# A change to a kernel

A Trainium2 kernel in raw Bass. Each change is traced through the code before it is run; then its result is given, and at the end why.

## The inputs

From the reference program:

~~~python
kernel_name = 'mk_audio_tower_d1_tok_audfeat512_r4_67791e'
~~~

The reference program's inputs, by name, type and shape:

~~~text
x: float32 [32, 375, 128]
L0_tok_qkv_w: float32 [128, 384]
L0_tok_qkv_b: float32 [384]
L0_tok_out_w: float32 [128, 128]
L0_tok_out_b: float32 [128]
L0_tok_ffn_w1: float32 [128, 512]
L0_tok_ffn_b1: float32 [512]
L0_tok_ffn_w2: float32 [512, 128]
L0_tok_ffn_b2: float32 [128]
L0_tok_n1_g: float32 [128]
L0_tok_n1_b: float32 [128]
L0_tok_n2_g: float32 [128]
L0_tok_n2_b: float32 [128]
L0_tok_conv_w: float32 [128, 128, 3]
L0_tok_conv_b: float32 [128]
L0_tok_cn_g: float32 [128]
L0_tok_cn_b: float32 [128]
L0_attn_Wq: float32 [64, 128]
L0_attn_Wk: float32 [64, 128]
L0_attn_Wv: float32 [128, 128]
L0_attn_log_lambda: float32 [1]
L0_ffn_Wr: float32 [128, 8]
L0_ffn_br: float32 [8]
L0_ffn_W1: float32 [8, 128, 512]
L0_ffn_b1: float32 [8, 512]
L0_ffn_W2: float32 [8, 512, 128]
L0_ffn_b2: float32 [8, 128]
~~~

## The kernel

This version passes the check below. Parts that the changes do not touch are left out, as marked.

~~~python
from contextlib import ExitStack
import concourse.bass as bass
import numpy as np
from concourse import mybir
ALU = mybir.AluOpType
ACT = mybir.ActivationFunctionType
AX = mybir.AxisListType
F32 = mybir.dt.float32
BF16 = mybir.dt.bfloat16
F32R = mybir.dt.float32r
U32 = mybir.dt.uint32
B, N, C = 32, 375, 128
CF, CK = 7, 20
ORDER = "KM KPM KF KM KMMFM KF KMMM KFM KM KFM KFM K KGMG K Q K M G KMM KK"
H, DK = 8, 16
TOP = max(1, min(int(N * 0.25), N - 1))
S = 96
NE = N + 1
Q_PART = (0, 0, 0, 1, 1, 2)
K_PART = (0, 1, 2, 0, 1, 0)
NC6 = len(Q_PART)
NT, TP = 3, 125
FF = 512
NF = FF // 128
NP = (N + 1) // 2
PT_, PR = 2, 94
D2 = 64
E = 8
VW = DK + 1
VPAD = 7 * VW + S
OW = 8 * (C + DK)
EPS = 1e-5
BIG = 3.0e38
SELF_SLOT = S - 1
K_ID, K_BM, K_TOK, K_ROW, K_M, K_E8, K_END = 0, 128, 896, 900, 1276, 1278, 1286
def later(b):
    return not (isinstance(b, int) and b == 0)
def pipeline(pick=None, split=None, head=None, tail=None, rest=None, experts=None):
    streams = {"P": pick, "Q": split, "G": head, "F": tail, "K": rest, "M": experts}
    for step in ORDER.replace(" ", ""):
        if streams[step]:
            next(streams[step], None)
def all_batches(eng, pick, split, head, tail, rest, experts):
    pipeline(pick(0), split(0), head(0))
    pipeline(pick(1), split(1), head(1), tail(0))
    pipeline(pick(2), split(2), head(2), tail(1), rest(0))
    pipeline(pick(3), split(3), head(3), tail(2), rest(1), experts(0))
    with eng.Fori(2, B - 2) as i:
        pipeline(pick(i + 2), split(i + 2), head(i + 2), tail(i + 1), rest(i), experts(i - 1))
    pipeline(None, None, None, tail(B - 1), rest(B - 2), experts(B - 3))
    pipeline(None, None, None, None, rest(B - 1), experts(B - 2))
    pipeline(None, None, None, None, None, experts(B - 1))
def no_steps(b):
    return iter(())
def shape_constants():
    k = np.zeros((128, K_END), np.float32)
    p = np.arange(128)
    k[:, K_ID:K_ID + 128] = np.eye(128)
    k[:, K_BM:K_BM + 768] = (p[:, None] // DK == np.arange(768)[None] // S)
    k[:, K_TOK:K_TOK + 3] = p[:, None] + TP * np.arange(3)[None]
    k[:, K_ROW:K_ROW + NE] = np.arange(NE)[None]
    k[:, K_M] = p == SELF_SLOT
    k[:, K_M + 1] = p != SELF_SLOT
    k[:, K_E8:K_E8 + 8] = np.arange(8)[None]
    return k
def audio_tower(nc, a, out):
    with ExitStack() as ctx:
        def sb(name, shape, dt=F32):
            return ctx.enter_context(nc.sbuf_tensor(name, shape, dt))
        def sem(name):
            return ctx.enter_context(nc.semaphore(name))
        idx_dram = nc.dram_tensor("top_idx_scratch", [2 * 128, S], F32, kind="Internal").ap()
        part_dram = nc.dram_tensor("qk_parts_scratch", [B, 6, C, NE], BF16, kind="Internal").ap()
        gate_dram = nc.dram_tensor("gate_scratch", [B, E * NP], F32, kind="Internal").ap()
        max_dram = nc.dram_tensor("top_max_scratch", [3, 2 * 128, S], BF16, kind="Internal").ap()
# ... lines 76 to 91 left out
        wv2 = sb("wv2", [128, C])
        lam = sb("lam", [128, 4])
        euler = sb("euler", [128, 1])
        wr = sb("wr", [128, E])
# ... lines 96 to 132 left out
        qrow = sb("qrow", [128, NT, C])
        q_hi = sb("q_hi", [128, NT, C], F32R)
        q_lo = sb("q_lo", [128, NT, C], F32R)
        v = sb("v", [128, NT, VPAD + 1])
        pick = sb("pick", [128, NT, H * S], F32R)
        place = sb("place", [S, H, NE], F32R)
        qsel = sb("qsel", [128, H * S])
        ex = sb("ex", [128, NT, H * S])
        rden = sb("rden", [S, H])
        onorm = sb("onorm", [S, H, DK])
        vmw = sb("vmw", [S, H, DK])
        on_all = sb("on_all", [S, H, DK])
        self_row = sb("self_row", [S, C])
        opad = [sb(f"opad{u}", [S, OW], F32R) for u in range(2)]
        attnT = sb("attnT", [128, N])
        r1 = sb("r1", [128, NT, C])
        st = [sb(f"st{u}", [128, NT, 6]) for u in range(2)]
        mv = [sb(f"mv{u}", [128, NT, 2]) for u in range(2)]
        veps = [sb(f"veps{u}", [128, NT]) for u in range(2)]
        rstd = [sb(f"rstd{u}", [128, NT]) for u in range(2)]
        xn = sb("xn", [128, NT, C])
        x1T = sb("x1T", [128, N])
        hT = sb("hT", [128, NF, N])
        yT = sb("yT", [128, N])
        xn2 = sb("xn2", [128, NT, C])
        x2p = sb("x2p", [128, N + 2])
        cp = sb("cp", [128, N + 2])
        mx = sb("mx", [128, NP])
        emn = sb("emn", [128, NP])
        el = sb("el", [128, NP])
        xn3 = sb("xn3", [128, PT_, C])
        hrow = sb("hrow", [128, PT_, C])
        hn = sb("hn", [128, PT_, C])
        hnT = sb("hnT", [128, NP])
        qa = sb("qa", [128, NP])
        ka = sb("ka", [128, NP])
        kk = sb("kk", [128, NP])
        v2 = sb("v2", [128, PT_, C])
        d2 = sb("d2", [128, PT_, NP])
        dmin = sb("dmin", [128, PT_])
        dbias = sb("dbias", [128, PT_])
        e2 = sb("e2", [128, PT_, NP])
        rs2 = sb("rs2", [128, PT_])
        rr2 = sb("rr2", [128, PT_])
        e2T = sb("e2T", [128, PT_, NP])
        h2 = sb("h2", [128, PT_, C])
        xn4 = sb("xn4", [128, PT_, C])
        lg = sb("lg", [128, PT_, E])
        m8 = sb("m8", [128, PT_, 8])
        i8 = sb("i8", [128, PT_, 8], U32)
        i8f = sb("i8f", [128, PT_, 8])
        nm1 = sb("nm1", [128, PT_])
        elg = sb("elg", [128, PT_, E])
        e12 = sb("e12", [128, PT_, 2])
        rse = sb("rse", [128, PT_])
        rre = sb("rre", [128, PT_])
        p12 = sb("p12", [128, PT_, 2])
        h2nT = sb("h2nT", [128, NP])
        gate = sb("gate", [128, PT_, E])
        gateB = sb("gateB", [128, PT_, E])
        gateA = sb("gateA", [128, PT_, E])
        gateT = sb("gateT", [E, NP])
        h2nT_m = sb("h2nT_m", [128, NP])
        h2_m = sb("h2_m", [128, PT_, C])
        moeT = sb("moeT", [128, NP])
        unused = sb("unused", [128, 2])
        mh = [sb(f"mh{u}", [128, NF, NP]) for u in range(2)]
        ostage = sb("ostage", [128, PT_, C])
        ps = ctx.enter_context(nc.psum_tensor("ps", [128, 8, 512], F32))
        s_w0 = sem("s_weights_of_phase_A_loaded")
        s_w = sem("s_weights_loaded")
        s_set = sem("s_constants_set")
        s_lam = sem("s_lambda")
        s_alone = sem("s_carries_a_wait")
        s_e = sem("s_euler")
        A = {n: sem("A_" + n) for n in (
            "x_loaded x_turned xT k_proj kT_ready q_proj qT_ready mean_ready kc_ready q1 q2 k1 k2 qrem krem q3 k3 "
            "q_out k_out stacked0 stacked1 scores maxed".split())}
        T = {n: sem("T_" + n) for n in "turned rows idx_ready idx_turned idx_col stored chain".split()}
        names = ("x_loaded idx_loaded nm_loaded x_turned xT k_proj kT kTc qv_proj q_rows q_hi q_lo v_rows pick place gathered qsel "
                 "s0 s1 s2 e0 e1 e2 av vmean on scattered attnT oproj xb aggr1 rstd1 xn1 x1_turned x1T "
                 "f0 f1 f2 f3 g0 g1 g2 g3 ffn2 yT y_turned aggr2 rstd2 xn2 x2_turned x2T conv cp mx emn el "
                 "el_turned aggr3 rstd3 hrow aggr4 rstd4 hn hn_turned hnT qk_proj v2_proj qa ka v2 dist dclip e2x e2_turned e2T "
                 "av2 h2 aggr5 rstd5 xn4 h2n_turned h2nT router lg elg gate gate_turned gateT bias2 gate_out gates0 gates1 h2_kept h2_held moeT out_turned "
                 "r1 kmean veps1 veps2 veps3 veps4 veps5 h2nT_m out_ready out_stored").split()
        Bs = {n: sem("B_" + n) for n in names}
        m_h = [sem("M_hidden01"), sem("M_hidden23")]
        m_relu = sem("M_relu")
        m_y = sem("M_y")
        m_gated = sem("M_gated")
        chain_f = sem("dve_chain_attention")
        chain_k = sem("dve_chain_rest")
        loads = [
            (kc[:], a["consts"]), (wqkv[:], a["qkv_w"]), (bqkT[:], a["qk_bT"]),
            (lam[:, 0:1], a["log_lambda"].to_broadcast([128, 1])),
            (bqv_bc[:, 0:C], a["qkv_b"][:, 0:C].to_broadcast([128, C])),
            (bqv_bc[:, C:2 * C], a["qkv_b"][:, 2 * C:3 * C].to_broadcast([128, C])),
            (wo[:], a["out_w"]), (bo_bc[:], a["out_b"].to_broadcast([128, C])),
            (w1[:], a["ffn_w1"]), (b1[:], a["ffn_b1"]),
            (w2[:], a["ffn_w2"].rearrange("(f p) c -> p f c", p=128)), (vecs[:], a["vecs"]),
            (cw[:], a["conv_w"]),
            (cng_bc[:], a["cn_g"].to_broadcast([128, C])), (cnb_bc[:], a["cn_b"].to_broadcast([128, C])),
            (wqq[:, 0:D2], a["WqT"]), (wqq[:, D2:], a["WqT"]), (wkk[:, 0:D2], a["WkT"]), (wkk[:, D2:], a["WkT"]),
            (wv2[:], a["WvT"]),
            (wr[:], a["Wr"]), (br_bc[:], a["br"].to_broadcast([128, E])),
            (mw1[:], a["W1"].rearrange("e p f -> p e f")), (mb1[:], a["mb1"]),
            (mw2[:], a["W2"].rearrange("e (f p) c -> p e f c", p=128)), (mb2[:], a["b2"]),
        ]
        EARLY = 4
        NSET = 14
        xd = a["x"].rearrange("b (t p) c -> b p t c", p=TP)
        od = out.rearrange("b (t p) c -> b p t c", p=PR)
        block = ctx.enter_context(nc.Block())
        @block.sync
        def _(sp):
            for dst, src in loads[:EARLY]:
                sp.dma_start(dst, src).then_inc(s_w0, 16)
            def x_load(b):
                if later(b):
                    sp.wait_ge(A["x_turned"], b)
                    sp.sem_inc(s_alone, 1)
                sp.dma_start(xa[0:TP], xd[bass.ds(b, 1)].rearrange("b p t c -> (b p) t c")).then_inc(A["x_loaded"], 16)
            def parts_out(b):
                for u, n in ((0, "q"), (1, "k")):
                    sp.wait_ge(A[n + "3"], b + 1)
                    sp.sem_inc(s_alone, 1)
                    sp.dma_start(part_dram[bass.ds(b, 1), 3 * u:3 * u + 3].rearrange("b k p n -> p (b k) n"),
                                 parts[u][:]).then_inc(A[n + "_out"], 16)
            def stack_in(b, u):
                if not isinstance(b, int) or b >= 2:
                    sp.wait_ge(A["scores"], 8 * (b - 1))
                    sp.sem_inc(s_alone, 1)
                sp.wait_ge(A["q_out"], 16 * (b + 1))
                sp.wait_ge(A["k_out"], 16 * (b + 1))
                sp.sem_inc(s_alone, 1)
                for stack, which, base in ((qstack, Q_PART, 0), (kstack, K_PART, 3)):
                    for c in range(NC6):
                        sp.dma_start(stack[u][DK * c:DK * c + DK],
                                     part_dram[bass.ds(b, 1), base + which[c]].rearrange("b (h d) n -> (b d) h n", d=DK)
                                     ).then_inc(A[f"stacked{u}"], 16)
# ... lines 273 to 303 left out
            def batch_loads(i):
                if later(i):
                    sp.wait_ge(s_set, NSET)
                    sp.wait_ge(Bs["pick"], i)
                sp.dma_start(idx_bc[0:TP], idx_flat[bass.ds(i, 1)].to_broadcast([TP, H * S])).then_inc(Bs["idx_loaded"], 16)
                if later(i):
                    sp.wait_ge(s_set, NSET)
# ... lines 311 to 317 left out
            def gates_move(i):
# ... lines 319 to 323 left out
                for half in range(2):
# ... lines 325 to 327 left out
                    sp.dma_start(gate_bc[:, 4 * half:4 * half + 4].rearrange("p e n -> p (e n)"),
                                 gate_dram[bass.ds(i, 1), 4 * half * NP:4 * (half + 1) * NP].to_broadcast([128, 4 * NP])
                                 ).then_inc(Bs[f"gates{half}"], 16)
            batch_loads(0)
# ... lines 332 to 338 left out
            gates_move(B - 1)
            sp.wait_ge(Bs["out_stored"], 16 * B)
        @block.tensor
        def _(pe):
# ... lines 343 to 359 left out
            def a_scores(b, u, ahead=None):
                pe.wait_ge(A[f"stacked{u}"], 16 * NC6 * (b - u + 2))
                for n in range(H):
                    if later(b) or n >= 2:
                        pe.wait_ge(A["maxed"], 8 * b + n - 1)
                    for t in range(NT):
                        last = mm(ps[0:TP, 3 * (n % 2) + t, 0:N], qstack[u][:, n, TP * t:TP * t + TP],
                                  kstack[u][:, n, 0:N], start=True, stop=True)
                    last.then_inc(A["scores"], 1)
                    if ahead and n in (0, 1, 2):
                        next(ahead)
# ... lines 371 to 398 left out
            W = Bs
            def head(b):
# ... lines 401 to 407 left out
                if later(b):
                    pe.wait_ge(W["r1"], b)
                pe.wait_ge(W["xT"], b + 1)
                mm(ps[:, 2, 0:N], wqkv[:, C:2 * C], xT[:], start=True, stop=True).then_inc(W["k_proj"], 1)
# ... lines 412 to 465 left out
            def rest(i):
# ... lines 467 to 480 left out
                for f in range(NF):
                    pe.wait_ge(W[f"g{max(f, 2)}"], i + 1)
                    last = mm(ps[:, 4, 0:N], w2[:, f, :], hT[:, f, :], start=(f == 0), stop=(f == NF - 1))
                last.then_inc(W["ffn2"], 1)
# ... lines 485 to 519 left out
                for t in range(PT_):
                    o = ps[0:PR, 4, NP * t:NP * t + NP]
                    mm(o, qa[:, PR * t:PR * t + PR], ka[:], start=True, stop=False)
                    last = mm(o, ones_f[D2:128, :], kk[D2:128, :], start=False, stop=True)
                last.then_inc(W["dist"], 1)
                yield
                pe.wait_ge(W["e2x"], i + 1)
# ... lines 527 to 555 left out
            def turn_out(b):
                pe.wait_ge(W["moeT"], b + 1)
                for t in range(PT_):
                    last = tr(ps[0:PR, 5, 256 + C * t:256 + C * t + C], moeT[:, PR * t:PR * t + PR], ident)
                last.then_inc(W["out_turned"], 1)
            def experts(b):
                def hidden(e):
                    if e == 0:
                        pe.wait_ge(W["h2nT_m"], b + 1)
                    for half in range(2):
                        if later(b) or e:
                            pe.wait_ge(m_relu, NF * (E * b + e) - 2 * (1 - half))
                        for k in range(2):
                            f = 2 * half + k
                            last = mm(ps[:, 6 + half, 256 * k:256 * k + NP], mw1[:, e, 128 * f:128 * f + 128], h2nT_m[:],
                                      start=True, stop=True)
                        last.then_inc(m_h[half], 1)
                def down(e):
                    if e == 0:
                        pe.wait_ge(W["gateT"], b + 1)
                        if later(b):
                            pe.wait_ge(W["out_ready"], b)
                        mm(ps[:, 5, 0:NP], mb2[:], gateT[:], start=True, stop=False).then_inc(W["bias2"], 1)
                    pe.wait_ge(m_gated, E * b + e + 1)
                    for f in range(NF):
                        last = mm(ps[:, 5, 0:NP], mw2[:, e, f, :], mh[e % 2][:, f, :],
                                  start=False, stop=(e == E - 1 and f == NF - 1))
                    last.then_inc(m_y, 1)
# ... lines 584 to 596 left out
        def _(act):
# ... lines 598 to 600 left out
            def a_evac(b):
# ... lines 602 to 606 left out
                if later(b):
                    act.wait_ge(A["kc_ready"], b)
                fn(kTa[:], ps[:, 6, 0:N], ACT.Identity, bias=bqkT[:, 1:2], accum_out=ksum[:, 0:1]).then_inc(A["kT_ready"], 1)
                act.wait_ge(A["q_proj"], b + 1)
                if later(b):
                    act.wait_ge(A["qrem"], b)
                    act.wait_ge(A["q_out"], 16 * b)
                fn(qTa[:], ps[:, 7, 0:N], ACT.Identity, bias=bqkT[:, 0:1])
                fn(parts[0][:, 0, 0:N], ps[:, 7, 0:N], ACT.Identity, bias=bqkT[:, 0:1]).then_inc(A["qT_ready"], 1)
                act.wait_ge(A["mean_ready"], b + 1)
                if later(b):
                    act.wait_ge(A["krem"], b)
                    act.wait_ge(A["k_out"], 16 * b)
                fn(kca[:], kTa[:], ACT.Identity, bias=ksum[:, 1:2])
                fn(parts[1][:, 0, 0:N], kTa[:], ACT.Identity, bias=ksum[:, 1:2]).then_inc(A["kc_ready"], 1)
                for u, n in ((0, "q"), (1, "k")):
                    act.wait_ge(A[n + "rem"], b + 1)
# ... lines 624 to 628 left out
            W = Bs
            def table_ahead(k, f):
                fn(unused[:, k:k + 1], kc[:, K_ID:K_ID + 1], f)
            def q_split(b):
                act.wait_ge(W["q_rows"], b + 1)
                fn(q_hi[0:TP], qrow[0:TP], ACT.Copy).then_inc(W["q_hi"], 1)
                yield
            def head(b):
                act.wait_ge(W["x_turned"], b + 1)
                fn(xT[:], ps[:, 2, 0:N], ACT.Copy).then_inc(W["xT"], 1)
                yield
                act.wait_ge(W["k_proj"], b + 1)
                fn(kT[:], ps[:, 2, 0:N], ACT.Identity, bias=bqkT[:, 1:2], accum_out=ksum_b[:, 0:1]).then_inc(W["kT"], 1)
                yield
            def tail(b):
                for t in range(NT):
                    act.wait_ge(W[f"s{t}"], b + 1)
                    fn(ex[0:TP, t, :].rearrange("p (a s) -> p a s", a=2), ps[0:TP, 0:2, 0:384],
                       ACT.Exp, scale=1.0 / float(np.sqrt(DK))).then_inc(W[f"e{t}"], 1)
                    yield
                yield
                act.wait_ge(W["scattered"], b + 1)
                fn(attnT[:], ps[:, 2, 0:N], ACT.Copy).then_inc(W["attnT"], 1)
                yield
            def rest(i):
                act.wait_ge(W["x1_turned"], i + 1)
                fn(x1T[:], ps[:, 3, 0:N], ACT.Identity, bias=vecs[:, 2:3], scale=vecs[:, 1:2]).then_inc(W["x1T"], 1)
                yield
                for f in range(NF):
                    act.wait_ge(W[f"f{f}"], i + 1)
                    fn(hT[:, f, :], ps[:, 4 - f % 2, 0:N], ACT.Gelu, bias=b1[:, f:f + 1]).then_inc(W[f"g{f}"], 1)
                    if f % 2:
                        yield
                table_ahead(1, ACT.Exp)
                yield
                yield
                act.wait_ge(W["x2_turned"], i + 1)
                fn(x2p[:, 1:N + 1], ps[:, 4, 0:N], ACT.Identity, bias=vecs[:, 4:5], scale=vecs[:, 3:4])
                fn(x2p[:, 0:1], ps[:, 4, N - 1:N], ACT.Identity, bias=vecs[:, 4:5], scale=vecs[:, 3:4])
                fn(x2p[:, N + 1:N + 2], ps[:, 4, 0:1], ACT.Identity, bias=vecs[:, 4:5], scale=vecs[:, 3:4]).then_inc(W["x2T"], 1)
                yield
                act.wait_ge(W["conv"], i + 1)
                fn(cp[:, 1:N + 1], ps[:, 3, 0:N], ACT.Identity, bias=vecs[:, 5:6]).then_inc(W["cp"], 1)
                act.wait_ge(W["mx"], i + 1)
                fn(emn[:], el[:], ACT.Exp).then_inc(W["emn"], 1)
                yield
                yield
                act.wait_ge(W["hn_turned"], i + 1)
                fn(hnT[:], ps[:, 3, 0:NP], ACT.Copy).then_inc(W["hnT"], 1)
                yield
                act.wait_ge(W["qk_proj"], i + 1)
                fn(qa[0:D2, :], ps[0:D2, 4, 0:NP], ACT.Copy)
                fn(qa[D2:128, :], ps[D2:128, 4, 0:NP], ACT.Square).then_inc(W["qa"], 1)
                fn(ka[0:D2, :], ps[0:D2, 4, 256:256 + NP], ACT.Copy, scale=-2.0)
                fn(kk[D2:128, :], ps[D2:128, 4, 256:256 + NP], ACT.Square).then_inc(W["ka"], 1)
                act.wait_ge(W["v2_proj"], i + 1)
                fn(v2[0:PR], ps[0:PR, 3, 0:256].rearrange("p (t c) -> p t c", t=PT_), ACT.Copy).then_inc(W["v2"], 1)
                yield
                act.wait_ge(W["dclip"], i + 1)
                for t in range(PT_):
                    last = fn(e2[0:PR, t, :], d2[0:PR, t, :], ACT.Exp, scale=lam[0:PR, 3:4], bias=dbias[0:PR, t:t + 1],
                              accum_out=rs2[0:PR, t:t + 1])
                last.then_inc(W["e2x"], 1)
                yield
                act.wait_ge(W["e2_turned"], i + 1)
                fn(e2T[0:PR].rearrange("p m n -> p (m n)"), ps[0:PR, 3, 0:PT_ * NP], ACT.Copy).then_inc(W["e2T"], 1)
                yield
                yield
                act.wait_ge(W["h2n_turned"], i + 1)
                if later(i):
                    act.wait_ge(W["h2nT_m"], i)
                fn(h2nT[:], ps[:, 3, 0:NP], ACT.Copy).then_inc(W["h2nT"], 1)
                yield
                act.wait_ge(W["lg"], i + 1)
                for t in range(PT_):
                    last = fn(elg[0:PR, t, :], lg[0:PR, t, :], ACT.Exp, bias=nm1[0:PR, t:t + 1], accum_out=rse[0:PR, t:t + 1])
                    last = fn(e12[0:PR, t, :], m8[0:PR, t, 0:2], ACT.Exp, bias=nm1[0:PR, t:t + 1])
                last.then_inc(W["elg"], 1)
                yield
                table_ahead(0, ACT.Gelu)
                act.wait_ge(W["gate_turned"], i + 1)
                if later(i):
                    act.wait_ge(W["bias2"], i)
                    act.wait_ge(W["gate_out"], 16 * i)
                fn(gateT[:], ps[0:E, 3, 0:NP], ACT.Copy).then_inc(W["gateT"], 1)
                yield
            def store(b):
                act.wait_ge(W["out_ready"], b + 1)
                act.dma_start(od[bass.ds(b, 1)].rearrange("b p t c -> (b p) t c"), ostage[0:PR]).then_inc(W["out_stored"], 16)
            def experts(b):
                def relu(e):
                    if e >= 2:
                        act.wait_ge(m_y, E * b + e - 1)
                    for f in range(NF):
                        if f % 2 == 0:
                            act.wait_ge(m_h[f // 2], E * b + e + 1)
                        fn(mh[e % 2][:, f, :], ps[:, 6 + f // 2, 256 * (f % 2):256 * (f % 2) + NP], ACT.Relu,
                           bias=mb1[:, NF * e + f:NF * e + f + 1]).then_inc(m_relu, 1)
                relu(0)
                if later(b):
                    store(b - 1)
                yield
                for e in range(E):
                    if e + 1 < E:
                        relu(e + 1)
                        yield
                    yield
                act.wait_ge(m_y, E * (b + 1))
                if later(b):
                    act.wait_ge(W["out_turned"], b)
                fn(moeT[:], ps[:, 5, 0:NP], ACT.Copy).then_inc(W["moeT"], 1)
                yield
            all_batches(act, no_steps, q_split, head, tail, rest, experts)
            store(B - 1)
        @block.gpsimd
        def _(pool):
            g = nc.gpsimd
            g.memset(mean_w[:], 1.0 / N).then_inc(s_set, 1)
            g.memset(ones_bf[:], 1.0).then_inc(s_set, 1)
            g.memset(ones_f[:], 1.0).then_inc(s_set, 1)
            g.memset(mhalf[:], -0.5).then_inc(s_set, 1)
            for u in range(2):
                g.memset(parts[u][:], 0.0).then_inc(s_set, 1)
            g.memset(negmax[:], 0.0).then_inc(s_set, 1)
            g.memset(opad[0][:].bitcast(F32), 0.0).then_inc(s_set, 1)
            g.memset(opad[1][:].bitcast(F32), 0.0).then_inc(s_set, 1)
            g.memset(cp[:], -BIG).then_inc(s_set, 1)
            g.memset(ka[:], 1.0).then_inc(s_set, 1)
            g.memset(v[:], 0.0).then_inc(s_set, 1)
# ... lines 758 to 763 left out
            pool.wait_ge(s_e, 1)
            g.tensor_tensor(lam[:, 1:2], euler[:], lam[:, 0:1], ALU.pow).then_inc(s_lam, 1)
            def split(b):
                for u, n, whole, ready in ((0, "q", qTa, "qT_ready"), (1, "k", kca, "kc_ready")):
                    pool.wait_ge(A[ready], b + 1)
                    if later(b):
                        pool.wait_ge(A[n + "3"], b)
                    g.tensor_tensor(rem[u][:], whole[:], parts[u][:, 0, 0:N], ALU.subtract).then_inc(A[n + "rem"], 1)
                for u, n in ((0, "q"), (1, "k")):
                    pool.wait_ge(A[n + "2"], b + 1)
                    g.tensor_tensor(parts[u][:, 2, 0:N], rem[u][:], parts[u][:, 1, 0:N], ALU.subtract).then_inc(A[n + "3"], 1)
            split(0)
            with pool.Fori(1, B) as b:
                split(b)
            def root(k, u, b, rows, nt):
                pool.wait_ge(Bs[f"veps{k}"], b + 1)
                g.tensor_tensor(rstd[u][0:rows, 0:nt], veps[u][0:rows, 0:nt], mhalf[0:rows, 0:nt], ALU.pow).then_inc(Bs[f"rstd{k}"], 1)
            def q_split(b):
                pool.wait_ge(Bs["q_hi"], b + 1)
                g.tensor_tensor(q_lo[0:TP].rearrange("p t c -> p (t c)"), qrow[0:TP].rearrange("p t c -> p (t c)"),
                                q_hi[0:TP].bitcast(F32).rearrange("p t c -> p (t c)"), ALU.subtract).then_inc(Bs["q_lo"], 1)
                yield
            def tail(b):
                for _ in range(5):
                    yield
                root(1, 0, b, TP, NT)
                yield
            def rest(i):
                for slot in range(ORDER.count("K")):
# ... lines 793 to 799 left out
                    if slot == 17:
# ... lines 801 to 804 left out
                        pool.sem_inc(s_alone, 1)
                        g.tensor_copy(h2nT_m[:], h2nT[:]).then_inc(Bs["h2nT_m"], 1)
                    yield
            def experts(b):
                def weigh(e):
                    pool.wait_ge(m_relu, NF * (E * b + e + 1))
                    if e % 4 == 0:
                        pool.wait_ge(Bs[f"gates{e // 4}"], 16 * (b + 1))
                    g.tensor_tensor(mh[e % 2][:], mh[e % 2][:], gate_bc[:, e, None, :].to_broadcast([128, NF, NP]),
                                    ALU.mult).then_inc(m_gated, 1)
                weigh(0)
                yield
# ... lines 817 to 823 left out
        def _(dve):
# ... lines 825 to 827 left out
            def setup(ins):
                cnt[0] += 1
                ins.then_inc(T["chain"], 1)
                dve.wait_ge(T["chain"], cnt[0])
            dve.wait_ge(s_lam, 1)
            setup(vv.tensor_scalar(lam[:, 1:2], lam[:, 1:2], 0.001, None, ALU.max))
            setup(vv.tensor_tensor(lam[:, 2:3], lam[:, 1:2], lam[:, 1:2], ALU.mult))
            setup(vv.tensor_scalar(lam[:, 1:2], lam[:, 2:3], 2.0, None, ALU.mult))
            setup(vv.reciprocal(lam[:, 2:3], lam[:, 1:2]))
            vv.tensor_scalar(lam[:, 3:4], lam[:, 2:3], -1.0, None, ALU.mult).then_inc(s_set, 1)
            dve.wait_ge(s_set, NSET)
            def a_batch(b):
                dve.wait_ge(A["kT_ready"], b + 1)
                vv.tensor_scalar(ksum[:, 1:2], ksum[:, 0:1], -1.0 / N, None, ALU.mult).then_inc(A["mean_ready"], 1)
            def a_max(b, ahead=None):
                for n in range(H):
                    if ahead is not None and n == 4:
                        a_batch(ahead)
                    dve.wait_ge(A["scores"], 8 * b + n + 1)
                    vv.tensor_reduce(maxes[0:TP, :, bass.ds(H * b + n, 1)].rearrange("p t k -> p (t k)"),
                                     ps[0:TP, 3 * (n % 2):3 * (n % 2) + 3, 0:N], AX.X, ALU.max).then_inc(A["maxed"], 1)
            a_batch(0)
            a_batch(1)
# ... lines 851 to 855 left out
            for gr in range(2):
# ... lines 857 to 863 left out
                for r in range(S // 8):
                    t8 = top_v[:, 8 * r:8 * r + 8]
                    setup(vv.max(t8, src[:]))
                    setup(vv.max_index(top_i[:, 8 * r:8 * r + 8], t8, src[:]))
                    if r < S // 8 - 1:
# ... lines 869 to 873 left out
                setup(vv.memset(top_v[:, TOP:S], 0.0))
                setup(vv.tensor_scalar(top_r[:], top_v[:], -1.0, None, ALU.mult))
                setup(vv.tensor_copy(top_p[0][:], top_r[:]))
                setup(vv.tensor_tensor(top_v[:], top_r[:], top_p[0][:], ALU.subtract))
                setup(vv.tensor_copy(top_p[1][:], top_v[:]))
                setup(vv.tensor_tensor(top_r[:], top_v[:], top_p[1][:], ALU.subtract))
                vv.tensor_copy(top_p[2][:], top_r[:]).then_inc(T["idx_ready"], 1)
                if gr == 0:
# ... lines 882 to 887 left out
            W = Bs
            def chained(b, sem_, per):
                k = [0]
                def link(ins, alone=False):
                    k[0] += 1
                    ins.then_inc(sem_, 1)
                    dve.wait_ge(sem_, b * per + k[0])
                    if alone:
                        dve.sem_inc(s_alone, 1)
                return link, k
            def moments(b, link, u, src, rows, nt, n):
                for t in range(nt):
                    last = vv.bn_stats(st[u][0:rows, t, :], src(t))
                link(last, alone=True)
                for t in range(nt):
                    last = vv.bn_aggr(mv[u][0:rows, t, :], st[u][0:rows, t, :])
                last.then_inc(W[f"aggr{n}"], 1)
                dve.wait_ge(W[f"aggr{n}"], b + 1)
                vv.tensor_scalar(veps[u][0:rows, 0:nt], mv[u][0:rows, 0:nt, 1], EPS, None, ALU.add).then_inc(W[f"veps{n}"], 1)
            def norm(b, link, u, src, dst, rows, nt, n):
                moments(b, link, u, src, rows, nt, n)
                dve.wait_ge(W[f"rstd{n}"], b + 1)
                for t in range(nt):
                    last = vv.tensor_scalar(dst(t), src(t), mv[u][0:rows, t, 0:1], rstd[u][0:rows, t:t + 1],
                                            ALU.subtract, ALU.mult)
                return last
            def row_picks(b):
                dve.wait_ge(W["idx_loaded"], 16 * (b + 1))
                if later(b):
                    dve.wait_ge(W["gathered"], b)
                for t in range(NT):
                    last = vv.tensor_scalar(pick[0:TP, t, :], idx_bc[0:TP, :], kc[0:TP, K_TOK + t:K_TOK + t + 1], None, ALU.is_equal)
                last.then_inc(W["pick"], 1)
                yield
            def head(b):
                yield
                dve.wait_ge(W["qv_proj"], b + 1)
                qv = ps[0:TP, 0:2, :].rearrange("p a c -> p (a c)")[:, 0:256 * NT].rearrange("p (t c) -> p t c", t=NT)
                vv.tensor_tensor(qrow[0:TP], qv[:, :, 0:C], bqv_bc[0:TP, None, 0:C].to_broadcast([TP, NT, C]), ALU.add).then_inc(W["q_rows"], 1)
                for t in range(NT):
                    last = vv.tensor_tensor(v[0:TP, t, 0:H * VW].rearrange("p (h c) -> p h c", c=VW)[:, :, 0:DK],
                                            qv[:, t, C:2 * C].rearrange("p (h c) -> p h c", c=DK),
                                            bqv_bc[0:TP, C:2 * C].rearrange("p (h c) -> p h c", c=DK), ALU.add)
                last.then_inc(W["v_rows"], 1)
                dve.wait_ge(W["kT"], b + 1)
                vv.tensor_scalar(ksum_b[:, 1:2], ksum_b[:, 0:1], -1.0 / N, None, ALU.mult).then_inc(W["kmean"], 1)
                dve.wait_ge(W["kmean"], b + 1)
                vv.tensor_scalar(kTc[:], kT[:], ksum_b[:, 1:2], None, ALU.add).then_inc(W["kTc"], 1)
                yield
                dve.wait_ge(W["gathered"], b + 1)
                vv.tensor_tensor(qsel[:].rearrange("p (a s) -> p a s", a=2), ps[:, 0:2, 0:384],
                                 kc[:, K_BM:K_BM + 768].rearrange("p (a s) -> p a s", a=2), ALU.mult).then_inc(W["qsel"], 1)
                dve.wait_ge(W["x_loaded"], 16 * (b + 1))
                vv.tensor_tensor(xb[0:TP], x[0:TP], bo_bc[0:TP, None, :].to_broadcast([TP, NT, C]), ALU.add).then_inc(W["xb"], 1)
                yield
            def tail(b):
                link, k = chained(b, chain_f, CF)
                dve.wait_ge(W["vmean"], b + 1)
                vm = ps[0:S, 2, 0:H * VW].rearrange("p (h c) -> p h c", c=VW)[:, :, 0:DK]
                if later(b):
                    dve.wait_ge(W["scattered"], b)
                vv.tensor_scalar(vmw[:], vm, kc[0:S, K_M + 1:K_M + 2], None, ALU.mult)
                link(vv.tensor_scalar(self_row[:].rearrange("p (h c) -> p h c", c=DK), vm, kc[0:S, K_M:K_M + 1], None, ALU.mult))
                link(vv.tensor_copy(opad[0][:, 0:C], self_row[:]))
                vv.tensor_tensor(opad[1][:, 0:C], self_row[:], opad[0][:, 0:C].bitcast(F32), ALU.subtract)
                yield
                vv.tensor_scalar(place[:, 0, :], kc[0:S, K_ROW:K_ROW + NE], idx_col[:, bass.ds(H * b, 1)],
                                 kc[0:S, K_M:K_M + 1], ALU.is_equal, ALU.max)
                for h in range(1, 4):
                    vv.tensor_scalar(place[:, h, :], kc[0:S, K_ROW:K_ROW + NE], idx_col[:, bass.ds(H * b + h, 1)],
# ... lines 958 to 967 left out
                for half in range(2):
                    last = vv.tensor_tensor(onorm[:, 4 * half:4 * half + 4, :], av[:, half, :, 0:DK],
                                            rden[:, 4 * half:4 * half + 4, None].to_broadcast([S, 4, DK]), ALU.mult)
                link(last)
                link(vv.tensor_tensor(on_all[:], onorm[:], vmw[:], ALU.subtract))
                hi, lo = (o[:].rearrange("p (h c) -> p h c", c=C + DK)[:, :, 0:DK] for o in opad)
                link(vv.tensor_copy(hi, on_all[:]))
                vv.tensor_tensor(lo, on_all[:], hi.bitcast(F32), ALU.subtract).then_inc(W["on"], 1)
                yield
                yield
                dve.wait_ge(W["oproj"], b + 1)
                dve.wait_ge(W["xb"], b + 1)
                vv.tensor_tensor(r1[0:TP].rearrange("p t c -> p (t c)"), ps[0:TP, 0, 0:NT * C],
                                 xb[0:TP].rearrange("p t c -> p (t c)"), ALU.add).then_inc(W["r1"], 1)
                dve.wait_ge(W["r1"], b + 1)
                if later(b):
                    dve.wait_ge(W["x1_turned"], b)
                norm(b, link, 0, lambda t: r1[0:TP, t, :], lambda t: xn[0:TP, t, :], TP, NT, 1).then_inc(W["xn1"], 1)
                assert k[0] == CF, ("CF", k[0])
                yield
            def rest(i):
                link, k = chained(i, chain_k, CK)
                yield
                yield
                yield
                dve.wait_ge(W["ffn2"], i + 1)
                vv.scalar_tensor_tensor(yT[:], ps[:, 4, 0:N], vecs[:, 0:1], x1T[:], ALU.add, ALU.add).then_inc(W["yT"], 1)
                yield
                dve.wait_ge(W["y_turned"], i + 1)
                norm(i, link, 1, lambda t: ps[0:TP, 3, C * t:C * t + C], lambda t: xn2[0:TP, t, :], TP, NT, 2).then_inc(W["xn2"], 1)
                yield
                yield
                dve.wait_ge(W["cp"], i + 1)
                link(vv.tensor_tensor(mx[:], cp[:, 0:2 * NP:2], cp[:, 1:2 * NP:2], ALU.max))
                link(vv.tensor_tensor(mx[:], mx[:], cp[:, 2:2 * NP + 1:2], ALU.max))
                vv.tensor_scalar(el[:], mx[:], 0.0, None, ALU.min).then_inc(W["mx"], 1)
                dve.wait_ge(W["emn"], i + 1)
                link(vv.tensor_scalar(emn[:], emn[:], -1.0, None, ALU.add))
                vv.scalar_tensor_tensor(el[:], mx[:], 0.0, emn[:], ALU.max, ALU.add).then_inc(W["el"], 1)
                yield
                dve.wait_ge(W["el_turned"], i + 1)
                moments(i, link, 1, lambda t: ps[0:PR, 4, C * t:C * t + C], PR, PT_, 3)
                for t in range(PT_):
                    last = vv.scalar_tensor_tensor(xn3[0:PR, t, :], ps[0:PR, 4, C * t:C * t + C], mv[1][0:PR, t, 0:1],
                                                   cng_bc[0:PR, :], ALU.subtract, ALU.mult)
                link(last)
                dve.wait_ge(W["rstd3"], i + 1)
                for t in range(PT_):
                    last = vv.scalar_tensor_tensor(hrow[0:PR, t, :], xn3[0:PR, t, :], rstd[1][0:PR, t:t + 1],
                                                   cnb_bc[0:PR, :], ALU.mult, ALU.add)
                link(last)
                norm(i, link, 1, lambda t: hrow[0:PR, t, :], lambda t: hn[0:PR, t, :], PR, PT_, 4).then_inc(W["hn"], 1)
                yield
                yield
                yield
                dve.wait_ge(W["dist"], i + 1)
                link(vv.tensor_scalar(d2[0:PR].rearrange("p t m -> p (t m)"), ps[0:PR, 4, 0:PT_ * NP], 0.0, None, ALU.max))
                link(vv.tensor_reduce(dmin[0:PR], d2[0:PR], AX.X, ALU.min))
                vv.tensor_scalar(dbias[0:PR], dmin[0:PR], lam[0:PR, 2:3], None, ALU.mult).then_inc(W["dclip"], 1)
                yield
                dve.wait_ge(W["e2x"], i + 1)
                link(vv.reciprocal(rr2[0:PR], rs2[0:PR]))
                yield
                dve.wait_ge(W["av2"], i + 1)
                for t in range(PT_):
                    last = vv.scalar_tensor_tensor(h2[0:PR, t, :], ps[0:PR, 4, C * t:C * t + C], rr2[0:PR, t:t + 1],
                                                   hrow[0:PR, t, :], ALU.mult, ALU.add)
                link(last)
                norm(i, link, 1, lambda t: h2[0:PR, t, :], lambda t: xn4[0:PR, t, :], PR, PT_, 5).then_inc(W["xn4"], 1)
                yield
                yield
                dve.wait_ge(W["router"], i + 1)
                logits = vv.tensor_tensor(lg[0:PR], ps[0:PR, 4, 0:PT_ * E].rearrange("p (t e) -> p t e", t=PT_),
                                          br_bc[0:PR, None, :].to_broadcast([PR, PT_, E]), ALU.add)
                link(logits, alone=True)
                for t in range(PT_):
                    last = vv.max(m8[0:PR, t, :], lg[0:PR, t, :])
                link(last)
                vv.tensor_scalar(nm1[0:PR], m8[0:PR, :, 0], -1.0, None, ALU.mult).then_inc(W["lg"], 1)
                for t in range(PT_):
                    last = vv.max_index(i8[0:PR, t, :], m8[0:PR, t, :], lg[0:PR, t, :])
                link(last)
                link(vv.tensor_copy(i8f[0:PR], i8[0:PR]))
                dve.wait_ge(W["elg"], i + 1)
                link(vv.reciprocal(rre[0:PR], rse[0:PR]))
                link(vv.tensor_tensor(p12[0:PR], e12[0:PR], rre[0:PR, :, None].to_broadcast([PR, PT_, 2]), ALU.mult))
                for t in range(PT_):
                    vv.tensor_scalar(gateA[0:PR, t, :], kc[0:PR, K_E8:K_E8 + E], i8f[0:PR, t, 0:1], p12[0:PR, t, 0:1],
                                     ALU.is_equal, ALU.mult)
                    last = vv.tensor_scalar(gateB[0:PR, t, :], kc[0:PR, K_E8:K_E8 + E], i8f[0:PR, t, 1:2], p12[0:PR, t, 1:2],
                                            ALU.is_equal, ALU.mult)
                link(last)
                vv.tensor_tensor(gate[0:PR], gateB[0:PR], gateA[0:PR], ALU.add).then_inc(W["gate"], 1)
                yield
                yield
                yield
                if later(i):
                    dve.wait_ge(W["h2_kept"], i)
                    if not isinstance(i, int) or i >= 2:
                        dve.wait_ge(W["out_stored"], 16 * (i - 1))
                    vv.tensor_copy(ostage[0:PR], h2_m[0:PR]).then_inc(W["h2_held"], 1)
                    dve.wait_ge(W["h2_held"], i)
                vv.tensor_copy(h2_m[0:PR], h2[0:PR]).then_inc(W["h2_kept"], 1)
                assert k[0] == CK, ("CK", k[0])
                yield
            def finish(b):
                dve.wait_ge(W["out_turned"], b + 1)
                dve.wait_ge(W["h2_held"], b + 1)
                vv.tensor_tensor(ostage[0:PR].rearrange("p t c -> p (t c)"), ps[0:PR, 5, 256:256 + PT_ * C],
                                 ostage[0:PR].rearrange("p t c -> p (t c)"), ALU.add).then_inc(W["out_ready"], 1)
            def experts(b):
                if later(b):
                    finish(b - 1)
                yield
            all_batches(dve, row_picks, no_steps, head, tail, rest, experts)
            dve.wait_ge(W["h2_kept"], B)
            dve.wait_ge(W["out_stored"], 16 * (B - 1))
            vv.tensor_copy(ostage[0:PR], h2_m[0:PR]).then_inc(W["h2_held"], 1)
            finish(B - 1)
def kernel(**inputs):
    import numpy as _np
    import concourse.bacc as _bacc
    from concourse import mybir as _mybir
    from concourse.bass_utils import run_bass_kernel_spmd as _run
    w = {k.split("_", 1)[1]: _np.asarray(v) for k, v in inputs.items() if k != "x"}
    tok = {k[4:]: v for k, v in w.items() if k.startswith("tok_")}
    att = {k[5:]: v for k, v in w.items() if k.startswith("attn_")}
    moe = {k[4:]: v for k, v in w.items() if k.startswith("ffn_")}
    laid = {
        "x": _np.asarray(inputs["x"]),
        "consts": shape_constants(),
        "qkv_w": tok["qkv_w"],
        "qkv_b": tok["qkv_b"].reshape(1, -1),
        "qk_bT": tok["qkv_b"][:2 * C].reshape(2, C).T,
        "out_w": tok["out_w"],
        "out_b": tok["out_b"].reshape(1, -1),
        "ffn_w1": tok["ffn_w1"],
# ... lines 1105 to 1123 left out
    for name, value in laid.items():
        value = _np.ascontiguousarray(value)
        arrays[f"in_{name}"] = value
        aps[name] = nc.dram_tensor(f"in_{name}", value.shape, _mybir.dt.from_np(value.dtype), kind="ExternalInput").ap()
    out = nc.dram_tensor("out_0", (B, NP, C), _mybir.dt.float32, kind="ExternalOutput").ap()
# ... lines 1129 to 1132 left out
~~~

## The check

Each version is built for the chip and then run in the instruction-level simulator with its race detector on. The run must end, and the outputs must be finite and agree with the reference within bounds. A version can fail by a data race, a semaphore race, a deadlock, NaN or inf, wrong values, a read of memory that it has not written, or a refusal by the build. The simulator fills memory that was never written with NaN and refuses most reads of bytes that still belong to an earlier tile.

## Change 1, to the kernel above

~~~diff
--- before.py
+++ after.py
@@ -181,9 +181,8 @@
         m8 = sb("m8", [128, PT_, 8])
         i8 = sb("i8", [128, PT_, 8], U32)
         i8f = sb("i8f", [128, PT_, 8])
-        nm1 = sb("nm1", [128, PT_])
-        elg = sb("elg", [128, PT_, E])
-        e12 = sb("e12", [128, PT_, 2])
+        lgd = sb("lgd", [128, PT_, E + 2])
+        elg = sb("elg", [128, PT_, E + 2])
         rse = sb("rse", [128, PT_])
         rre = sb("rre", [128, PT_])
         p12 = sb("p12", [128, PT_, 2])
@@ -214,7 +213,7 @@
                  "f0 f1 f2 f3 g0 g1 g2 g3 ffn2 yT y_turned aggr2 rstd2 xn2 x2_turned x2T conv cp mx emn el "
                  "el_turned aggr3 rstd3 hrow aggr4 rstd4 hn hn_turned hnT qk_proj v2_proj qa ka v2 dist dclip e2x e2_turned e2T "
                  "av2 h2 aggr5 rstd5 xn4 h2n_turned h2nT router lg elg gate gate_turned gateT bias2 gate_out gates0 gates1 h2_kept h2_held moeT out_turned "
-                 "r1 kmean veps1 veps2 veps3 veps4 veps5 h2nT_m out_ready out_stored").split()
+                 "r1 kmean dpos veps1 veps2 veps3 veps4 veps5 h2nT_m out_ready out_stored").split()
         Bs = {n: sem("B_" + n) for n in names}
         m_h = [sem("M_hidden01"), sem("M_hidden23")]
         m_relu = sem("M_relu")
@@ -684,6 +683,9 @@
                 act.wait_ge(W["v2_proj"], i + 1)
                 fn(v2[0:PR], ps[0:PR, 3, 0:256].rearrange("p (t c) -> p t c", t=PT_), ACT.Copy).then_inc(W["v2"], 1)
                 yield
+                act.wait_ge(W["dist"], i + 1)
+                fn(d2[0:PR].rearrange("p t m -> p (t m)"), ps[0:PR, 4, 0:PT_ * NP], ACT.Relu).then_inc(W["dpos"], 1)
+                act.wait_ge(W["dpos"], i + 1)
                 act.wait_ge(W["dclip"], i + 1)
                 for t in range(PT_):
                     last = fn(e2[0:PR, t, :], d2[0:PR, t, :], ACT.Exp, scale=lam[0:PR, 3:4], bias=dbias[0:PR, t:t + 1],
@@ -700,10 +702,7 @@
                 fn(h2nT[:], ps[:, 3, 0:NP], ACT.Copy).then_inc(W["h2nT"], 1)
                 yield
                 act.wait_ge(W["lg"], i + 1)
-                for t in range(PT_):
-                    last = fn(elg[0:PR, t, :], lg[0:PR, t, :], ACT.Exp, bias=nm1[0:PR, t:t + 1], accum_out=rse[0:PR, t:t + 1])
-                    last = fn(e12[0:PR, t, :], m8[0:PR, t, 0:2], ACT.Exp, bias=nm1[0:PR, t:t + 1])
-                last.then_inc(W["elg"], 1)
+                fn(elg[0:PR], lgd[0:PR], ACT.Exp).then_inc(W["elg"], 1)
                 yield
                 table_ahead(0, ACT.Gelu)
                 act.wait_ge(W["gate_turned"], i + 1)
@@ -1021,9 +1020,8 @@
                 yield
                 yield
                 dve.wait_ge(W["dist"], i + 1)
-                link(vv.tensor_scalar(d2[0:PR].rearrange("p t m -> p (t m)"), ps[0:PR, 4, 0:PT_ * NP], 0.0, None, ALU.max))
-                link(vv.tensor_reduce(dmin[0:PR], d2[0:PR], AX.X, ALU.min))
-                vv.tensor_scalar(dbias[0:PR], dmin[0:PR], lam[0:PR, 2:3], None, ALU.mult).then_inc(W["dclip"], 1)
+                link(vv.tensor_reduce(dmin[0:PR], ps[0:PR, 4, 0:PT_ * NP].rearrange("p (t m) -> p t m", t=PT_), AX.X, ALU.min))
+                vv.tensor_scalar(dbias[0:PR], dmin[0:PR], 0.0, lam[0:PR, 2:3], ALU.max, ALU.mult).then_inc(W["dclip"], 1)
                 yield
                 dve.wait_ge(W["e2x"], i + 1)
                 link(vv.reciprocal(rr2[0:PR], rs2[0:PR]))
@@ -1043,14 +1041,17 @@
                 for t in range(PT_):
                     last = vv.max(m8[0:PR, t, :], lg[0:PR, t, :])
                 link(last)
-                vv.tensor_scalar(nm1[0:PR], m8[0:PR, :, 0], -1.0, None, ALU.mult).then_inc(W["lg"], 1)
+                vv.tensor_tensor(lgd[0:PR, :, 0:E], lg[0:PR], m8[0:PR, :, 0:1].to_broadcast([PR, PT_, E]), ALU.subtract)
+                vv.tensor_tensor(lgd[0:PR, :, E:E + 2], m8[0:PR, :, 0:2], m8[0:PR, :, 0:1].to_broadcast([PR, PT_, 2]),
+                                 ALU.subtract).then_inc(W["lg"], 1)
                 for t in range(PT_):
                     last = vv.max_index(i8[0:PR, t, :], m8[0:PR, t, :], lg[0:PR, t, :])
                 link(last)
                 link(vv.tensor_copy(i8f[0:PR], i8[0:PR]))
                 dve.wait_ge(W["elg"], i + 1)
+                link(vv.tensor_reduce(rse[0:PR], elg[0:PR, :, 0:E], AX.X, ALU.add))
                 link(vv.reciprocal(rre[0:PR], rse[0:PR]))
-                link(vv.tensor_tensor(p12[0:PR], e12[0:PR], rre[0:PR, :, None].to_broadcast([PR, PT_, 2]), ALU.mult))
+                link(vv.tensor_tensor(p12[0:PR], elg[0:PR, :, E:E + 2], rre[0:PR, :, None].to_broadcast([PR, PT_, 2]), ALU.mult))
                 for t in range(PT_):
                     vv.tensor_scalar(gateA[0:PR, t, :], kc[0:PR, K_E8:K_E8 + E], i8f[0:PR, t, 0:1], p12[0:PR, t, 0:1],
                                      ALU.is_equal, ALU.mult)
~~~

### Trace

1. The hunks, in order.
 - Buffers: `nm1` and `e12` go. `lgd` [128, 2, 10] is new, and `elg` grows from [128, 2, 8] to [128, 2, 10].
 - Semaphores: `dpos` joins `Bs`.
 - Scalar engine, distance step: waits `dist`, Relu of `ps[0:PR, 4, 0:PT_ * NP]` into `d2`, increments and waits `dpos`, then waits `dclip`.
 - Scalar engine, router step: four Exps become one, `lgd` to `elg`.
 - Vector engine, distance step: the clip into `d2` goes. `dmin` is now reduced straight from PSUM bank 4, and `dbias` does max with 0, then multiply.
 - Vector engine, router step: two subtractions fill `lgd`, `rse` becomes a `tensor_reduce` of `elg`, and `p12` reads `elg[:, :, E:E + 2]`.

2. Space and semaphores. The old three buffers held 2 + 16 + 4 = 22 floats per partition, and the new two hold 20 + 20 = 40. Growth is 72 bytes, so no sum is needed. One semaphore is added. `A` has 23 names, `T` 7 and `Bs` somewhat over 100, so the 256 on the core, of which some are reserved, are not reached.

3. Does the chain count still meet `assert k[0] == CK` with CK = 20? Links in `rest` after the change:
 - moments 2: 1
 - two for `mx`: 3
 - `emn`: 4
 - moments 3: 5
 - `xn3`: 6
 - `hrow`: 7
 - moments 4: 8
 - `dmin`: 9
 - `rr2`: 10
 - `h2`: 11
 - moments 5: 12
 - logits: 13
 - `m8`: 14
 - `max_index`: 15
 - `i8f`: 16
 - `rse`: 17
 - `rre`: 18
 - `p12`: 19
 - gates: 20

 The clip took one away and the `rse` reduction gives one back. Batch 0 ends at 20, batch 16 at 340 and batch 31 at 640, and each wait is `b * per + k[0]`. The assert holds.

4. Values of the distance step. The old `dmin` was min over max(d, 0), and the new value is max(min d, 0). Max with a constant is monotone, so the two agree. `vv.tensor_scalar(dbias[0:PR], dmin[0:PR], 0.0, lam[0:PR, 2:3], ALU.max, ALU.mult)` has one immediate and one pointer. The Trainium skill's page on DVE scalar operands says an immediate is fp32 whatever the other scalar's dtype, so the mix is allowed. `lam[:, 2:3]` comes from the setup chain, finished before `dve.wait_ge(s_set, NSET)`. `dmin` is covered by its link wait.

5. Values of the router step. exp(lg - m8[0]) equals the old Exp with bias `nm1`. Columns 8 and 9 of `lgd` hold m8[0] - m8[0] and m8[1] - m8[0], so `elg[:, :, E:E + 2]` is the old `e12`. The sum takes only `0:E`, so those two columns stay out of `rse`. The result is the same up to rounding.

6. Who writes `lgd` before ACT reads it? Two Vector instructions do, and the second carries `.then_inc(W["lg"], 1)`. The first has no increment, but both are on the strict FIFO Vector queue, and a next Vector op does not start until the pipe empties. They write disjoint columns, and `m8` and `lg` are linked before. ACT waits `W["lg"]` at i + 1: 1 for batch 0, 17 for batch 16, 32 for batch 31. All ten columns are filled.

7. Reuse of `lgd` and `elg`. The next `lgd` write on DVE follows `dve.wait_ge(W["elg"], i + 1)` of the previous batch, so the Exp has finished reading. The next Exp waits for `lg` of the next batch, which comes after the linked `rse` and `p12` reads. Both directions close.

8. `d2` on ACT. The Relu writes it and `act.wait_ge(W["dpos"], i + 1)` stands before the Exp, so the same-engine read after write carries a semaphore. `dpos` has one producer and steps by 1 per batch. `dbias` is covered by `dclip`. The next batch's Relu overwrites `d2` after the Exp that fed `e2x`; PE passes `pe.wait_ge(W["e2x"], i + 1)` before it can make the next `dist`, and ACT waits for that. Ordered.

9. Can this block? DVE waits only `dist` before producing `dclip`. ACT waits `dist`, then its own `dpos`, then `dclip`. PE gives `dist` before `pe.wait_ge(W["e2x"], i + 1)`. No cycle forms.

10. Is every reader finished before bank 4 is reused? PE waits for `e2x` after the distance matmuls. ACT raises it after `dpos` (its Relu done) and after `dclip` (the DVE reduction done). Later parts of PE `rest` are left out, but the printed wait covers both readers.

11. What orders the two bank 4 readers against each other? ACT:
 `act.wait_ge(W["dist"], i + 1)` then `fn(d2[0:PR]..., ps[0:PR, 4, 0:PT_ * NP], ACT.Relu)`.
 DVE:
 `dve.wait_ge(W["dist"], i + 1)` then `link(vv.tensor_reduce(dmin[0:PR], ps[0:PR, 4, 0:PT_ * NP]..., AX.X, ALU.min))`.
 Both are released by the same increment. The ranges are identical: bank 4, partitions 0 to 93, columns 0 to 375 (2 × 188 = 376). ACT waits for `dclip` only after issuing the Relu, and DVE never waits for `dpos`.

12. The width in step 11 is 376 columns: NP = 188 and PT_ = 2. That is 1504 bytes, inside the 2 KiB bank, so neither access leaves it. At batch 0 both gates open at `dist` = 1, at batch 16 at 17, at batch 31 at 32. With both engines idle there, the two reads of some hundreds of cycles overlap.

13. Does a pair of reads matter? As data alone it is harmless. The Trainium skill's PSUM page says two different engines on one bank × quadrant at once raise `PSUM_COLLISION`, ScalarE read with VectorE read included, and that the readers mostly get wrong data. It asks for a guard by bank, not by address. In the old code DVE alone read this bank at this step and ACT took `d2` from SBUF; the change creates the pair in quadrants 0, 1 and 2.

14. Do the printed neighbours have such a pair? ACT's `moeT` read of bank 5 waits `m_y`, which follows `out_ready` through PE, so it is ordered behind `finish`. ACT's `hnT`, `v2` and `e2T` read bank 3 with no DVE read released by the same event. The bank 4 pair is the only unordered one among the changed lines.

15. Weighing. Counts, values, `lgd`, `elg`, `d2` and reuse of bank 4 all close. The one fault is the ACT Relu against the DVE `tensor_reduce` on bank 4, first met in batch 0 and repeated every batch. The remaining doubt is whether a pair of reads counts as a bank conflict in the check. By the hardware rule it does, so the forecast is a PSUM bank conflict.

Verdict before the run: it fails with a data race (chance of passing: 36 in 100).

### Result

The version failed with a data race.

~~~text
PsumBankConflict: PSUM bank conflict (core 0): Activation READ(ps) and the earlier DVE READ(ps) both use PSUM bank 4, partitions 0-31, and nothing orders them: the earlier instruction is DVE instruction #490 and engine Activation is only synchronized with DVE instructions through #489.
Prior Instruction I-3639 : DVE TensorReduce wait:S[B_dist]>=1 out=[dt.float32@dmin_set:[[2, 94], [1, 2]]] in=[dt.float32@ps_set+2048:[[4096, 94], [188, 2], [1, 188]]] op=AluOpType.min axis=AxisListType.X  update:S[dve_chain_rest]++1
Current Instruction I-2288 : ACT Activation wait:S[B_dist]>=1 out=[dt.float32@d2_set:[[376, 94], [1, 376]]] in=[dt.float32@ps_set+2048:[[4096, 94], [1, 376]], 0, 1, 0] func=ActivationFunctionType.Relu  update:S[B_dpos]++1
~~~

## Trying a fix

Step 11 found this: DVE #490, the TensorReduce, and the ACT Relu I-2288 both wait only for B_dist>=1 and read bank 4; ACT is synchronized only through #489. The Relu needs an order behind the reduction, which the existing `dclip` increment supplies.

~~~diff
--- before.py
+++ after.py
@@ -685,7 +685,7 @@
                 yield
                 act.wait_ge(W["dist"], i + 1)
+                act.wait_ge(W["dclip"], i + 1)
                 fn(d2[0:PR].rearrange("p t m -> p (t m)"), ps[0:PR, 4, 0:PT_ * NP], ACT.Relu).then_inc(W["dpos"], 1)
                 act.wait_ge(W["dpos"], i + 1)
-                act.wait_ge(W["dclip"], i + 1)
                 for t in range(PT_):
                     last = fn(e2[0:PR, t, :], d2[0:PR, t, :], ACT.Exp, scale=lam[0:PR, 3:4], bias=dbias[0:PR, t:t + 1],
~~~

`dclip` is raised after the chain wait on the reduction, so the Relu starts only when that bank 4 read is done. DVE needs only `dist` to raise `dclip`, so no cycle forms. The Exp still follows both waits, and `e2x` still releases the bank after both readers. Link and semaphore counts stay the same. The remaining risk is a fault in the router step that the first stop hid; its order closes in the printed lines. Chance of passing: 91 in 100.

The patched version passed the check.

The run confirms that the patched kernel passes with the Relu behind the reduction; it was not run on a chip. The patch cures the fault and keeps the whole change. It gives up the overlap of the Relu with the reduction, and also with the `dbias` step, which the bank alone did not require. The forecast's "DVE needs only `dist`" is false: `link` also waits on `chain_k`, incremented by the reduction itself.

## Why change 1 failed

The deciding rule is on the Trainium skill's PSUM page: two different engines may not access one bank and 32-partition quadrant at once, and two reads count. Before the change only the Vector clip read the distances in PSUM; the Exp took `d2` from SBUF behind `dclip`. A chip is exposed too: where the reads overlap, the page gives `PSUM_COLLISION`, status 1004. How often they would overlap was not run.

The trace in hindsight. Steps 11 to 13 decided it, with the right pair, bank and release.

Step 6 is false in "a next Vector op does not start until the pipe empties": the Vector page adds that an op that is not held starts earlier, and warns that the drain is no visibility fence. Step 9 is false in "DVE waits only `dist`": the reduce's link also makes the Vector engine wait on `chain_k` before `dclip`.

The recount of 20 links, 72 bytes and 1504 bytes holds. The first result settles step 15's doubt: two reads do count as a bank conflict. The patched version keeps the `lgd` and `elg` changes and passes, so the check accepts them. Step 10 rested partly on left-out lines of `rest`; the pass shows no fault there.

To carry over. When a change makes a second engine access a PSUM bank that another engine also uses, check that the two accesses are ordered wherever they share a 32-partition quadrant, two reads and disjoint columns included; a shared wait on the producing matmul orders neither against the other.
